# A change to a kernel

A Trainium2 kernel in Tile. Each change is traced through the code before it is run; then its result is given, and at the end why.

## The inputs

From the reference program:

~~~python
kernel_name = 'mk_adaln_d2_jaxref_r8_197e6f'
~~~

The reference program's inputs, by name, type and shape:

~~~text
L0_attn_x: float32 [16, 256, 128]
L0_attn_Wqkv: float32 [128, 384]
L0_attn_bqkv: float32 [384]
L0_attn_Wout: float32 [128, 128]
L0_attn_bout: float32 [128]
L0_attn_rel_emb: float32 [511, 8]
L0_ffn_router_w: float32 [128, 16]
L0_ffn_router_b: float32 [16]
L0_ffn_gate_up_proj: float32 [16, 128, 256]
L0_ffn_gate_up_bias: float32 [16, 256]
L0_ffn_down_proj: float32 [16, 128, 128]
L0_ffn_down_bias: float32 [16, 128]
L0_c: float32 [16, 128]
L0_wmod: float32 [128, 768]
L1_attn_Wk: float32 [128, 1024]
L1_attn_Wv: float32 [128, 1024]
L1_attn_Wo: float32 [1024, 128]
L1_attn_gate: float32 [16, 2]
L1_attn_freqs: float32 [16, 64]
L1_ffn_W_r: float32 [128, 128]
L1_ffn_W_k: float32 [128, 128]
L1_ffn_W_v: float32 [128, 128]
L1_ffn_mu_r: float32 [128]
L1_ffn_mu_k: float32 [128]
L1_c: float32 [16, 128]
L1_wmod: float32 [128, 768]
~~~

## The kernel

This version passes the check below.

~~~python
import math
from contextlib import ExitStack
import concourse.bass as bass
import concourse.tile as tile
from concourse import mybir
from concourse.bass import ts
from concourse.masks import make_identity
from concourse._compat import with_exitstack
F32 = mybir.dt.float32
AF = mybir.ActivationFunctionType
ALU = mybir.AluOpType
AX = mybir.AxisListType
ENG = mybir.EngineType
IN_ORDER = {ENG.PE, ENG.DVE, ENG.Activation, ENG.Pool}
P = 128
B, T, D = 16, 256, 128
NIT = T // P
NCH = B // 2
EPS = 1e-5
NH, DH = 16, 8
NU, NS = 2, 2
NR = NU * NS
ONES = 16
QSCALE = 1.0 / math.sqrt(DH)
ROUTED = (2, 7)
NE, TOPK = 16, 4
ALPHA, LIMIT = 1.702, 7.0
GONE = -3.0e38
HD = 1024
NJ = HD // P
PHASE = 10.0
ROUND = 12582912.0
TWO_PI = 2.0 * math.pi
TWO_PI_IN = 6.283185
PI_IN = 3.1415925
TWO_PI_HI = 6.28125
TWO_PI_LO = TWO_PI - TWO_PI_HI
@with_exitstack
def tile_adaln_two_layers(ctx: ExitStack, tc: tile.TileContext, a: dict, out: bass.AP):
    nc = tc.nc
    const = ctx.enter_context(tc.tile_pool(name="const", bufs=1))
    small = ctx.enter_context(tc.tile_pool(name="small", bufs=4))
    def load(name, shape, src):
        t = const.tile(shape, F32, tag=name, name=name)
        nc.sync.dma_start(t, src)
        return t
    ident = const.tile([P, P], F32, tag="ident", name="ident")
    make_identity(nc, ident)
    neg_half4 = const.tile([P, 4], F32, tag="neg_half4", name="neg_half4")
    nc.gpsimd.memset(neg_half4, -0.5)
    neg_half = neg_half4[:, 0:NIT]
    neg_one = const.tile([P, 4], F32, tag="neg_one", name="neg_one")
    nc.gpsimd.memset(neg_one, -1.0)
    half_pi = const.tile([P, 1], F32, tag="half_pi", name="half_pi")
    ramp = const.tile([P, NE], F32, tag="ramp", name="ramp")
    inv_sqrt_t = const.tile([P, NIT], F32, tag="inv_sqrt_t", name="inv_sqrt_t")
    def later_constants():
        nc.gpsimd.memset(half_pi, math.pi / 2)
        nc.gpsimd.iota(ramp, [[-1, NE]], base=NE, channel_multiplier=0, allow_small_or_imprecise_dtypes=True)
        nc.gpsimd.iota(inv_sqrt_t, [[P, NIT]], base=1, channel_multiplier=1, allow_small_or_imprecise_dtypes=True)
        nc.gpsimd.tensor_tensor(inv_sqrt_t, inv_sqrt_t, neg_half, ALU.pow)
    setup_pool = tc.tile_pool(name="setup", bufs=1, side="right")
    setup = setup_pool.__enter__()
    cT0 = setup.tile([P, B], F32, tag="cT0", name="cT0")
    nc.sync.dma_start(cT0, a["c0T"])
    wmod0 = setup.tile([P, 6 * D], F32, tag="wmod0", name="wmod0")
    nc.sync.dma_start(wmod0, a["wmod0"])
    x = []
    for b in range(B):
        t = const.tile([P, NIT, D], F32, tag=f"x{b}", name=f"x{b}")
        x.append(t)
    def load_x(b, queue=nc.sync):
        queue.dma_start(x[b], a["x"][b].rearrange("(i p) d -> p i d", p=P))
    load_x(0, nc.scalar)
    load_x(1, nc.scalar)
    wq = load("wq", [P, NU, P], a["wq"])
    wk = load("wk", [P, NU, P], a["wk"])
    wv = load("wv", [P, P], a["wv"])
    bq = load("bq", [P, NR], a["bq"])
    of_head = load("of_head", [P, NS], a["of_head"])
    bk = load("bk", [P, NU], a["bk"])
    rel = load("rel", [P, T], a["rel"])
    bv_col = load("bv_col", [P, 1], a["bv"])
    wout = load("wout", [P, D], a["wout"])
    bout_bc = load("bout_bc", [P, D], a["bout"].partition_broadcast(P))
    wr = load("wr", [P, NE], a["router_w"])
    br_bc = load("br_bc", [P, NE], a["router_b"].partition_broadcast(P))
    for b in range(2, B):
        load_x(b)
    freqs = load("freqs", [P, NJ], a["freqs"])
    gates = const.tile([P, NJ, 2], F32, tag="gates", name="gates")
    by_parity = a["gate"].rearrange("(j two) c -> two j c", two=2)
    for i in range(2):
        nc.sync.dma_start(gates[i * 64 : (i + 1) * 64], by_parity[i].partition_broadcast(64))
    wr_now = load("wr_now", [P, D], a["WrT"])
    wk_now = load("wk_now", [P, D], a["WkT"])
    w_v = load("w_v", [P, D], a["WvT"])
    mu_r = load("mu_r", [P, 1], a["mu_r"])
    mu_k = load("mu_k", [P, 1], a["mu_k"])
    def gated(dst, src, pool, tag):
        shape = list(dst.shape)
        sign = pool.tile(shape, F32, tag=f"{tag}_sign", name=f"{tag}_sign")
        nc.vector.tensor_scalar(sign, src, 0.0, 2.0, ALU.is_ge, ALU.mult)
        size = pool.tile(shape, F32, tag=f"{tag}_size", name=f"{tag}_size")
        nc.vector.scalar_tensor_tensor(size, sign, 1.0, src, ALU.subtract, ALU.mult)
        nc.vector.tensor_scalar(size, size, 0.25, None, ALU.max)
        nc.vector.scalar_tensor_tensor(dst, sign, 1.0, size, ALU.subtract, ALU.mult)
    mod = [const.tile([P, 6, B], F32, tag=f"mod{n}", name=f"mod{n}") for n in range(2)]
    gbT0, gaT1, gbT1 = (const.tile([P, B], F32, tag=nm, name=nm) for nm in ("gbT0", "gaT1", "gbT1"))
    ga0 = const.tile([P, B, D], F32, tag="ga0", name="ga0")
    def silu(n, c, pool):
        sig = pool.tile([P, B], F32, tag=f"silu_sig{n}", name=f"silu_sig{n}")
        nc.scalar.activation(sig, c, AF.Sigmoid)
        sc = pool.tile([P, B], F32, tag=f"silu{n}", name=f"silu{n}")
        nc.vector.tensor_mul(sc, c, sig)
        return sc
    def modulation(n, wmod, sc, ks, psum):
        pm = psum.tile([P, len(ks), B], F32, tag="m", name=f"pmod{n}_{ks[0]}")
        for i, k in enumerate(ks):
            nc.tensor.matmul(pm[:, i, :], wmod[:, ts(k, D)], sc, start=True, stop=True)
        nc.vector.tensor_copy(mod[n][:, ks[0] : ks[-1] + 1, :], pm)
        for k in (1, 4):
            if k in ks:
                nc.vector.tensor_scalar(mod[n][:, k, :], mod[n][:, k, :], 1.0, None, ALU.add)
    def figures(c, tag):
        stats = small.tile([P, 4, nc.vector.BN_STATS_DIM], F32, tag="stats", name=f"stats_{tag}_{c}")
        mv = small.tile([P, 4, nc.vector.BN_AGGR_DIM], F32, tag="mv", name=f"mv_{tag}_{c}")
        for i in range(4):
            nc.vector.bn_stats(stats[:, i, :], x[2 * c + i // 2][:, i % 2, :])
            nc.vector.bn_aggr(mv[:, i, :], stats[:, i, :])
        return mv
    def normalizer(c, mv, pool, tag):
        rstd = pool.tile([P, 4], F32, tag=f"rstd_{tag}", name=f"rstd_{tag}_{c}")
        nc.gpsimd.tensor_scalar(rstd, mv[:, :, 1], EPS, None, ALU.add)
        nc.gpsimd.tensor_tensor(rstd, rstd, neg_half4, ALU.pow)
        off = pool.tile([P, 4], F32, tag=f"mean_{tag}", name=f"mean_{tag}_{c}")
        nc.gpsimd.tensor_tensor(off, mv[:, :, 0], neg_one, ALU.mult)
        nc.gpsimd.tensor_tensor(off, off, rstd, ALU.mult)
        return rstd, off
    def normed(c, scale_off, pool, tag, place="hn3"):
        rstd, off = scale_off
        hn = pool.tile([P, 4, D], F32, tag=place, name=f"hn_{tag}_{c}")
        for i in range(4):
            nc.scalar.activation(
                hn[:, i, :],
                x[2 * c + i // 2][:, i % 2, :],
                AF.Identity,
                bias=off[:, i : i + 1],
                scale=rstd[:, i : i + 1],
            )
        return hn
    def turned(c, hn, psum, tag):
        pt = psum.tile([P, 4, P], F32, tag="m", name=f"pln_{tag}_{c}")
        for i in range(4):
            nc.tensor.transpose(pt[:, i, :], hn[:, i, :], ident)
        return pt
    def modulated(c, pt, shift, scale, dsts):
        for k in range(2):
            b = 2 * c + k
            nc.scalar.activation(
                dsts[k],
                pt[:, 2 * k : 2 * k + 2, :].rearrange("p i t -> p (i t)"),
                AF.Identity,
                bias=mod[1][:, shift, b : b + 1],
                scale=mod[1][:, scale, b : b + 1],
            )
    with ExitStack() as moe_scope:
        moe_in = moe_scope.enter_context(tc.tile_pool(name="moe_in", bufs=1))
        hT2 = [moe_in.tile([P, 2, T], F32, tag=f"hT2_{c}", name=f"hT2_{c}") for c in range(NCH)]
        def load_moe(name, shape, src):
            t = moe_in.tile(shape, F32, tag=name, name=name)
            nc.sync.dma_start(t, src)
            return t
        w_gu = load_moe("w_gu", [P, NE, 2 * D], a["gate_up"].rearrange("e h f -> h e f"))
        b_gu = load_moe("b_gu", [P, 2, NE], a["gate_up_b"])
        w_dn = load_moe("w_dn", [P, NE, D], a["down"].rearrange("e i h -> i e h"))
        b_dn = load_moe("b_dn", [NE, D], a["down_b"])
        logits = moe_in.tile([P, 4 * NCH, NE], F32, tag="logits", name="logits")
        scores_of = moe_in.tile([P, 4 * NCH, NE], F32, tag="scores", name="scores")
        score = [scores_of[:, 4 * c : 4 * c + 4, :] for c in range(NCH)]
        logit = [logits[:, 4 * c : 4 * c + 4, :] for c in range(NCH)]
        def route(c, rt):
            m = 4 * (c - ROUTED[ROUTED.index(c) - 1] if c != ROUTED[0] else c + 1)
            lg = logits[:, 4 * c + 4 - m : 4 * c + 4, :]
            shape = [P, m, NE]
            def tl(nm):
                return rt.tile([P, m, NE], F32, tag=f"rt_{nm}", name=f"rt_{nm}_{c}")
            def tl1(nm, k=0):
                return rt.tile([P, m], F32, tag=f"rt_{nm}", name=f"rt_{nm}_{c}_{k}")
            def wide(t):
                return t.unsqueeze(2).to_broadcast(shape)
            left, top = lg, None
            for k in range(TOPK):
                yield "late"
                most = tl1(f"most{min(k, 1)}", k)
                nc.vector.tensor_reduce(most, left, AX.X, ALU.max)
                top = top if k else most
                at = tl("at")
                nc.vector.tensor_tensor(at, left, wide(most), ALU.is_equal)
                nc.vector.tensor_tensor(at, at, ramp.unsqueeze(1).to_broadcast(shape), ALU.mult)
                yield "late"
                first = tl1("first", k)
                nc.vector.tensor_reduce(first, at, AX.X, ALU.max)
                nc.vector.tensor_tensor(at, at, wide(first), ALU.is_equal)
                yield "late"
                rest = tl("left")
                nc.vector.scalar_tensor_tensor(rest, at, GONE, left, ALU.mult, ALU.add)
                left = rest
            yield "late"
            chosen = tl("chosen")
            nc.vector.tensor_tensor(chosen, left, lg, ALU.not_equal)
            e = tl("exp")
            nc.vector.tensor_tensor(e, lg, wide(top), ALU.subtract)
            nc.scalar.activation(e, e, AF.Exp)
            nc.vector.tensor_tensor(e, e, chosen, ALU.mult)
            yield "late"
            total = tl1("total")
            nc.vector.tensor_reduce(total, e, AX.X, ALU.add)
            nc.vector.reciprocal(total, total)
            nc.vector.tensor_tensor(scores_of[:, 4 * c + 4 - m : 4 * c + 4, :], e, wide(total), ALU.mult)
        cross = moe_scope.enter_context(tc.tile_pool(name="cross", bufs=2))
        wide_pool = moe_scope.enter_context(tc.tile_pool(name="wide", bufs=3))
        dram = moe_scope.enter_context(tc.tile_pool(name="moe_dram", bufs=2, space=bass.MemoryType.DRAM))
        SOME = 4
        scTs, rows_, wide = {}, {}, {}
        def spread_scores(c, psum):
            psc = psum.tile([NE, 4, P], F32, tag="m", name=f"psc_{c}")
            for i in range(4):
                nc.tensor.transpose(psc[:, i, :], score[c][:, i, :], ident)
            scTs[c] = cross.tile([NE, 2 * T], F32, tag="scT", name=f"scT_{c}")
            nc.scalar.activation(scTs[c], psc.rearrange("e i t -> e (i t)"), AF.Copy, scale=1.0 / ALPHA)
            rows_[c] = dram.tile([NE, 2 * T], F32, tag="rows", name=f"scores_{c}")
            nc.sync.dma_start(rows_[c], scTs[c])
        def widened(q):
            c, h = divmod(q, NE // SOME)
            wide[q] = wide_pool.tile([P, SOME, 2 * T], F32, tag="wide", name=f"wide_{q}")
            nc.sync.dma_start(wide[q], rows_[c][h * SOME : (h + 1) * SOME, :].partition_broadcast(P))
        with ExitStack() as scope:
            ap = scope.enter_context(tc.tile_pool(name="attn", bufs=2))
            ap1 = scope.enter_context(tc.tile_pool(name="attn1", bufs=1))
            rt = scope.enter_context(tc.tile_pool(name="route", bufs=2))
            p_m = scope.enter_context(tc.tile_pool(name="pa_m", bufs=8, space=bass.MemoryType.PSUM))
            scope.enter_context(tc.manual_schedule(engines=IN_ORDER))
            home = {"psum": p_m}
            def bank(shape, nm):
                return home["psum"].tile(shape, F32, tag="m", name=nm)
            v_aug = [ap1.tile([P, 4, NH, 32], F32, tag=f"v_aug{i}", name=f"v_aug{i}") for i in range(2)]
            maxima = [ap1.tile([P, NIT, P], F32, tag=f"maxima{i}", name=f"maxima{i}") for i in range(3)]
            ga_bias = cross.tile([P, B, D], F32, tag="ga_bias", name="ga_bias", bufs=1)
            def filled(i):
                nc.gpsimd.memset(v_aug[i], 0.0)
                nc.gpsimd.memset(v_aug[i][:, :, :, DH : DH + 1], 1.0)
            sc0 = silu(0, cT0, setup)
            def rest_of_setup():
                modulation(0, wmod0, sc0, (3, 4, 5), p_m)
                pg = bank([B, D], "pgate")
                nc.tensor.matmul(pg, sc0, wmod0[:, ts(2, D)], start=True, stop=True)
                rows = setup.tile([B, D], F32, tag="rows", name="rows")
                gated(rows, pg, setup, "rows")
                there = dram.tile([B, D], F32, tag="ga_rows", name="ga_rows", bufs=1)
                nc.sync.dma_start(there, rows)
                nc.sync.dma_start(ga0, there.partition_broadcast(P))
                pb = bank([P, D], "pbias")
                nc.tensor.matmul(pb, bv_col.to_broadcast([P, P]), wout, start=True, stop=True)
                bias = ap1.tile([P, D], F32, tag="bias", name="bias")
                nc.vector.tensor_tensor(bias, pb, bout_bc, ALU.add)
                yield "late"
                gated(gbT0, mod[0][:, 5, :], setup, "gb0")
                for i in range(5):
                    yield "late"
                nc.gpsimd.tensor_scalar(b_dn, b_dn, ALPHA, None, ALU.mult)
                for q in range(4):
                    yield "late"
                    some = slice(4 * q, 4 * q + 4)
                    nc.gpsimd.tensor_tensor(
                        ga_bias[:, some, :], ga0[:, some, :], bias.unsqueeze(1).to_broadcast([P, 4, D]), ALU.mult
                    )
            qs, ks, outs = {}, {}, {}
            rounds = [(b, r) for b in range(B) for r in range(NR)]
            def scores(n):
                b, r = rounds[n]
                c, k = divmod(b, 2)
                s = [bank([P, NIT, T], f"s_{n}_{g}") for g in range(4)]
                for i in range(NIT):
                    for g in range(4):
                        rows_ = slice(32 * g, 32 * g + 32)
                        nc.tensor.matmul(
                            s[g][:, i, :],
                            qs[c][rows_, r, k, ts(i, P)],
                            ks[c][rows_, r // NS, k, :],
                            start=True,
                            stop=True,
                        )
                return s
            def row_maxima(n, s):
                mx = maxima[n % 3]
                for g in range(4):
                    nc.vector.tensor_reduce(mx[:, :, 32 * g + ONES], s[g], AX.X, ALU.max, negate=True)
                return mx
            def with_maxima(n, mx):
                b, r = rounds[n]
                c, k = divmod(b, 2)
                pm = bank([P, NIT, P], f"pmx_{n}")
                for i in range(NIT):
                    nc.tensor.transpose(pm[:, i, :], mx[:, i, :], ident)
                q2 = ap.tile([P, T], F32, tag="q2", name=f"q2_{n}")
                nc.vector.tensor_tensor(q2, qs[c][:, r, k, :], pm.rearrange("p i t -> p (i t)"), ALU.add)
                return q2
            def weights(n, q2):
                b, r = rounds[n]
                c, k = divmod(b, 2)
                e = ap.tile([P, 4, NIT, T], F32, tag="exp", name=f"exp_{n}")
                st = [bank([P, NIT, T], f"st_{n}_{g}") for g in range(4)]
                for i in range(NIT):
                    for g in range(4):
                        rows_ = slice(32 * g, 32 * g + 32)
                        nc.tensor.matmul(
                            st[g][:, i, :],
                            ks[c][rows_, r // NS, k, ts(i, P)],
                            q2[rows_, :],
                            start=True,
                            stop=True,
                        )
                for g in range(4):
                    nc.scalar.activation(e[:, g, :, :], st[g], AF.Exp, scale=QSCALE)
                return e
            def values(n, e):
                b, r = rounds[n]
                c, k = divmod(b, 2)
                u, s = divmod(r, NS)
                v_cols = v_aug[c % 2].rearrange("p i h x -> p i (h x)")
                at = 256 * u + 16 * s
                po = bank([P, T], f"po_{n}")
                for i in range(NIT):
                    for g in range(4):
                        nc.tensor.matmul(
                            po[32 * g : 32 * g + 32, :],
                            v_cols[:, 2 * k + i, at + 64 * g : at + 64 * g + 32],
                            e[:, g, i, :],
                            start=(i == 0),
                            stop=(i == NIT - 1),
                        )
                if r == 0:
                    outs[b] = cross.tile([P, NU, T], F32, tag="o", name=f"o_{b}")
                o = outs[b][:, u, :]
                if s == 0:
                    nc.scalar.copy(o, po)
                else:
                    upper = ap.tile([P, T], F32, tag="upper", name=f"upper_{n}")
                    nc.scalar.copy(upper, po)
                    nc.gpsimd.tensor_tensor(o, o, upper, ALU.add)
            def normalized(c, tag):
                stats = small.tile([P, 4, nc.vector.BN_STATS_DIM], F32, tag="stats", name=f"stats_{tag}_{c}")
                mv = small.tile([P, 4, nc.vector.BN_AGGR_DIM], F32, tag="mv", name=f"mv_{tag}_{c}")
                rstd = small.tile([P, 4], F32, tag="rstd", name=f"rstd_{tag}_{c}")
                hn = cross.tile([P, 4, D], F32, tag="hn4", name=f"hn_{tag}_{c}")
                for k in range(2):
                    for i in range(2 * k, 2 * k + 2):
                        nc.vector.bn_stats(stats[:, i, :], x[2 * c + k][:, i % 2, :])
                        nc.vector.bn_aggr(mv[:, i, :], stats[:, i, :])
                    half = rstd[:, 2 * k : 2 * k + 2]
                    nc.gpsimd.tensor_scalar(half, mv[:, 2 * k : 2 * k + 2, 1], EPS, None, ALU.add)
                    nc.gpsimd.tensor_tensor(half, half, neg_half, ALU.pow)
                    for i in range(2 * k, 2 * k + 2):
                        nc.gpsimd.tensor_scalar(
                            hn[:, i, :],
                            x[2 * c + k][:, i % 2, :],
                            mv[:, i, 0:1],
                            rstd[:, i : i + 1],
                            ALU.subtract,
                            ALU.mult,
                        )
                    yield "dve"
                return hn
            def scaled(c, hn, shift, scale, dst, tag):
                pt = bank([P, 4, P], f"pln_{tag}_{c}")
                for i in range(4):
                    nc.tensor.transpose(pt[:, i, :], hn[:, i, :], ident)
                for k in range(2):
                    b = 2 * c + k
                    nc.scalar.activation(
                        dst[:, k, :],
                        pt[:, 2 * k : 2 * k + 2, :].rearrange("p i t -> p (i t)"),
                        AF.Identity,
                        bias=mod[0][:, shift, b : b + 1],
                        scale=mod[0][:, scale, b : b + 1],
                    )
            def project(c):
                yield "dve"
                if c:
                    hn = yield from normalized(c, "a0")
                else:
                    f = normalizer(c, figures(c, "a0"), small, "a0")
                    hn = normed(c, f, cross, "a0", "hn4")
                    filled(0)
                    for t in maxima:
                        nc.gpsimd.memset(t, 0.0)
                yield "mid"
                hT = ap.tile([P, 2, T], F32, tag="hT", name=f"hT_{c}")
                h2 = hT.rearrange("p k t -> p (k t)")
                scaled(c, hn, 0, 1, hT, "a0")
                qx = ap.tile([P, NR, 2, T], F32, tag="qx", name=f"qx_{c}")
                kx = ap.tile([P, NU, 2, T], F32, tag="kx", name=f"kx_{c}")
                qs[c], ks[c] = qx, kx
                for u in range(NU):
                    yield "mid"
                    pq = bank([P, 2, T], f"pq_{c}_{u}")
                    nc.tensor.matmul(pq, wq[:, u, :], h2, start=True, stop=True)
                    for s in range(NS):
                        r = NS * u + s
                        nc.scalar.activation(
                            qx[:, r, :, :], pq, AF.Identity, bias=bq[:, r : r + 1], scale=of_head[:, s : s + 1]
                        )
                    yield "end"
                    pk = bank([P, 2, T], f"pk_{c}_{u}")
                    nc.tensor.matmul(pk, wk[:, u, :], h2, start=True, stop=True)
                    yield "take"
                    nc.vector.scalar_tensor_tensor(
                        kx[:, u, :, :],
                        pk,
                        bk[:, u : u + 1],
                        rel.unsqueeze(1).to_broadcast([P, 2, T]),
                        ALU.add,
                        ALU.add,
                    )
                yield "mid"
                pv = bank([P, 4, D], f"pv_{c}")
                for i in range(4):
                    nc.tensor.matmul(pv[:, i, :], h2[:, ts(i, P)], wv, start=True, stop=True)
                nc.scalar.copy(v_aug[c % 2][:, :, :, 0:DH], pv.rearrange("p i (h d) -> p i h d", d=DH))
            def attn_end(b):
                o = outs.pop(b)
                yield "end"
                pt = bank([P, NIT, NU, P], f"pot_{b}")
                for i in range(NIT):
                    for u in range(NU):
                        nc.tensor.transpose(pt[:, i, u, :], o[:, u, ts(i, P)], ident)
                yield "take"
                heads_ = pt.rearrange("p i u (h x) -> p i (u h) x", x=16)
                inv = small.tile([P, NIT, NH], F32, tag="inv", name=f"inv_{b}")
                nc.vector.reciprocal(inv, heads_[:, :, :, DH])
                on = cross.tile([P, NIT, NH, DH], F32, tag="heads", name=f"heads_{b}")
                nc.vector.tensor_tensor(
                    on, heads_[:, :, :, 0:DH], inv.unsqueeze(3).to_broadcast([P, NIT, NH, DH]), ALU.mult
                )
                yield "mid"
                pu = bank([P, NIT, P], f"pu_{b}")
                for i in range(NIT):
                    nc.tensor.transpose(pu[:, i, :], on[:, i, :, :].rearrange("p h d -> p (h d)"), ident)
                oT = cross.tile([P, NIT, P], F32, tag="oT", name=f"oT_{b}")
                nc.scalar.copy(oT, pu)
                yield "end"
                py = bank([P, NIT, D], f"py_{b}")
                for i in range(NIT):
                    nc.tensor.matmul(py[:, i, :], oT[:, i, :], wout, start=True, stop=True)
                yield "take"
                y = cross.tile([P, NIT, D], F32, tag="y", name=f"y_{b}")
                wide = [P, NIT, D]
                nc.vector.tensor_tensor(y, py, ga0[:, b, :].unsqueeze(1).to_broadcast(wide), ALU.mult)
                nc.gpsimd.tensor_tensor(x[b], x[b], ga_bias[:, b, :].unsqueeze(1).to_broadcast(wide), ALU.add)
                nc.gpsimd.tensor_tensor(x[b], x[b], y, ALU.add)
            def routed(c):
                pl = bank([P, 4, NE], f"pl_{c}")
                h2 = hT2[c].rearrange("p k t -> p (k t)")
                for i in range(4):
                    nc.tensor.matmul(pl[:, i, :], h2[:, ts(i, P)], wr, start=True, stop=True)
                return pl
            def with_bias(c, pl):
                nc.vector.tensor_tensor(logit[c], pl, br_bc.unsqueeze(1).to_broadcast([P, 4, NE]), ALU.add)
            def chunk_end(c):
                yield from attn_end(2 * c + 1)
                yield "dve"
                hn = yield from normalized(c, "f0")
                yield "mid"
                scaled(c, hn, 3, 4, hT2[c], "f0")
                yield "end"
                pl = routed(c)
                yield "take"
                with_bias(c, pl)
                if c in ROUTED:
                    start(route(c, rt), rank=2)
            tasks = []
            def start(steps, rank=1):
                tasks.append([next(steps), steps, rank])
                tasks.sort(key=lambda t: t[2])
            def take_step(place, all_of_them=False):
                for t in list(tasks):
                    if t[0] == place:
                        t[0] = next(t[1], None)
                        if t[0] is None:
                            tasks.remove(t)
                        if not all_of_them:
                            return
            start(project(0), rank=0)
            take_step("dve")
            modulation(0, wmod0, sc0, (0, 1), p_m)
            start(rest_of_setup(), rank=2)
            for place in ("mid", "mid", "end", "take"):
                take_step(place)
            filled(1)
            later_constants()
            def first_scores(c):
                yield "mid"
                spread_scores(c, p_m)
                if c == 0:
                    widened(0)
                    widened(1)
            q2s, es = {}, {}
            for n in range(len(rounds) + 2):
                if n < len(rounds):
                    if n % (2 * NR) == 0 and rounds[n][0] + 2 < B:
                        start(project(rounds[n][0] // 2 + 1), rank=0)
                    if n in (len(rounds) - NR, len(rounds) - NR + 1):
                        start(first_scores(n - (len(rounds) - NR)))
                    s = scores(n)
                    take_step("dve")
                    mx = row_maxima(n, s)
                else:
                    take_step("dve")
                if 1 <= n <= len(rounds):
                    es[n - 1] = weights(n - 1, q2s.pop(n - 1))
                if n >= 3 and rounds[n - 3][1] == NR - 1:
                    b = rounds[n - 3][0]
                    start(chunk_end(b // 2) if b % 2 else attn_end(b))
                if n >= 2:
                    values(n - 2, es.pop(n - 2))
                take_step("mid")
                take_step("end")
                take_step("take", True)
                if n < len(rounds):
                    q2s[n] = with_maxima(n, mx)
                take_step("late")
            take_step("take", True)
        setup_pool.__exit__(None, None, None)
        late = ctx.enter_context(tc.tile_pool(name="late", bufs=1, side="right"))
        lp = ctx.enter_context(tc.tile_pool(name="norm1", bufs=2, side="right"))
        fp = ctx.enter_context(tc.tile_pool(name="figures1", bufs=NCH, side="right"))
        def load_late(name, shape, src):
            t = late.tile(shape, F32, tag=name, name=name)
            nc.sync.dma_start(t, src)
            return t
        w_k1 = load_late("w_k1", [P, HD], a["Wk"])
        w_v1 = load_late("w_v1", [P, HD], a["Wv"])
        w_assoc = load_late("w_assoc", [P, NJ, D], a["Wo"].rearrange("(j p) f -> p j f", p=P))
        with ExitStack() as scope:
            mp = scope.enter_context(tc.tile_pool(name="moe", bufs=2))
            mp3 = scope.enter_context(tc.tile_pool(name="moe3", bufs=3))
            behind = scope.enter_context(tc.tile_pool(name="behind", bufs=2))
            p_g, p_u, p_acc, p_m = (
                scope.enter_context(tc.tile_pool(name=nm, bufs=n, space=bass.MemoryType.PSUM))
                for nm, n in (("pe_g", 3), ("pe_u", 2), ("pe_acc", 2), ("pe_m", 1))
            )
            scope.enter_context(tc.manual_schedule(engines=IN_ORDER))
            N = 2 * T
            accs, work = {}, {}
            def gate_up(n):
                c, e = divmod(n, NE)
                h2 = hT2[c].rearrange("p k t -> p (k t)")
                pg = p_g.tile([P, N], F32, tag="g", name=f"pg_{n}")
                nc.tensor.matmul(pg, w_gu[:, e, 0 : 2 * D : 2], h2, start=True, stop=True)
                pu = p_u.tile([P, N], F32, tag="u", name=f"pup_{n}")
                nc.tensor.matmul(pu, w_gu[:, e, 1 : 2 * D : 2], h2, start=True, stop=True)
                g = mp3.tile([P, N], F32, tag="g", name=f"g_{n}")
                nc.vector.tensor_scalar(g, pg, b_gu[:, 0, e : e + 1], LIMIT, ALU.add, ALU.min)
                u = mp3.tile([P, N], F32, tag="u", name=f"u_{n}", bufs=4)
                nc.scalar.activation(u, pu, AF.Identity, bias=b_gu[:, 1, e : e + 1])
                nc.scalar.activation(pg, g, AF.Silu, scale=ALPHA)
                nc.gpsimd.tensor_scalar(u, u, LIMIT, -LIMIT, ALU.min, ALU.max)
                work[n] = pg, u
            def act(n):
                c, e = divmod(n, NE)
                pg, u = work.pop(n)
                nc.vector.scalar_tensor_tensor(u, u, 1.0, pg, ALU.add, ALU.mult)
                nc.gpsimd.tensor_tensor(u, u, wide[n // SOME][:, n % SOME, :], ALU.mult)
                work[n] = u
            def down(n):
                c, e = divmod(n, NE)
                if e == 0:
                    accs[c] = p_acc.tile([P, N], F32, tag="acc", name=f"acc_{c}")
                    nc.tensor.matmul(accs[c], b_dn, scTs[c], start=True, stop=False)
                nc.tensor.matmul(accs[c], w_dn[:, e, :], work.pop(n), start=False, stop=(e == NE - 1))
            def chunk_end1(c):
                acc = accs.pop(c)
                o = mp.tile([P, 2, T], F32, tag="o", name=f"o_{c}")
                for k in range(2):
                    b = 2 * c + k
                    nc.scalar.activation(o[:, k, :], acc[:, ts(k, T)], AF.Identity, scale=gbT0[:, b : b + 1])
                return o
            def into_stream(c, o):
                pt = p_m.tile([P, 2, NIT, D], F32, tag="m", name=f"pmo_{c}")
                for k in range(2):
                    for i in range(NIT):
                        nc.tensor.transpose(pt[:, k, i, :], o[:, k, ts(i, P)], ident)
                for k in range(2):
                    b = 2 * c + k
                    nc.vector.tensor_tensor(x[b], pt[:, k], x[b], ALU.add)
            times = mp.tile([P, T], F32, tag="times", name="times", bufs=1)
            nc.gpsimd.iota(times, [[1, T]], base=0, channel_multiplier=0, allow_small_or_imprecise_dtypes=True)
            def prepare():
                cT1 = mp.tile([P, B], F32, tag="cT1", name="cT1", bufs=1)
                nc.sync.dma_start(cT1, a["c1T"])
                wmod1 = mp.tile([P, 6 * D], F32, tag="wmod1", name="wmod1", bufs=1)
                nc.sync.dma_start(wmod1, a["wmod1"])
                yield
                yield
                sc1 = silu(1, cT1, behind)
                yield
                modulation(1, wmod1, sc1, tuple(range(6)), p_m)
                yield
                gated(gaT1, mod[1][:, 2, :], behind, "ga1")
                yield
                gated(gbT1, mod[1][:, 5, :], behind, "gb1")
                yield
                for p in range(NJ // 2):
                    theta = mp.tile([P, 2, T], F32, tag="theta", name=f"theta{p}", bufs=1)
                    for k in range(2):
                        nc.scalar.activation(theta[:, k, :], times, AF.Copy, scale=freqs[:, 2 * p + k : 2 * p + k + 1])
                    yield
                    turns = mp.tile([P, 2, T], F32, tag="turns", name=f"turns{p}", bufs=1)
                    nc.scalar.activation(turns, theta, AF.Copy, bias=ROUND, scale=1.0 / TWO_PI)
                    yield
                    nc.scalar.activation(turns, turns, AF.Copy, bias=-ROUND)
                    yield
                    for part in (TWO_PI_HI, TWO_PI_LO):
                        nc.vector.scalar_tensor_tensor(theta, turns, -part, theta, ALU.mult, ALU.add)
                        yield
                    nc.vector.tensor_scalar(rotor[:, 2 * p : 2 * p + 2, 1, :], theta, PI_IN, -PI_IN, ALU.min, ALU.max)
                    yield
                for j in range(NJ):
                    for w, i in ((w_pos, 0), (w_assoc, 1)):
                        nc.scalar.activation(w[:, j, :], w_assoc[:, j, :], AF.Copy, scale=gates[:, j, i : i + 1])
                        yield
                for h in range(2):
                    nc.scalar.activation(w_k1[:, ts(h, 512)], w_k1[:, ts(h, 512)], AF.Copy, scale=PHASE / TWO_PI)
                    yield
                for w, mu, rest, t in ((wr_now, mu_r, rest_r, wr_before), (wk_now, mu_k, rest_k, wk_before)):
                    nc.gpsimd.tensor_scalar(rest, mu, -1.0, 1.0, ALU.mult, ALU.add)
                    yield
                    nc.scalar.activation(t, w, AF.Copy, scale=rest)
                    yield
                    nc.scalar.activation(w, w, AF.Copy, scale=mu)
                    yield
                tokens(0)
                yield
                pt = turned(0, hns.pop(0), p_m, "a1")
                yield
                into_tokens(0, pt)
            hTs, figs, hns = {}, {}, {}
            def tokens(c):
                hns[c] = normed(c, figs.pop(c), lp, "a1")
            def into_tokens(c, pt):
                hTs[c] = lp.tile([P, 2, T], F32, tag="hT3", name=f"hT3_{c}")
                modulated(c, pt, 0, 1, [hTs[c][:, k, :] for k in range(2)])
            def turn_rotor(j):
                cos, sin = rotor[:, j, 0, :], rotor[:, j, 1, :]
                nc.scalar.activation(cos, sin, AF.Abs)
                nc.scalar.activation(cos, cos, AF.Sin, bias=half_pi, scale=-1.0)
                nc.scalar.activation(sin, sin, AF.Sin)
            rotor = late.tile([P, NJ, 2, T], F32, tag="rotor", name="rotor")
            w_pos = late.tile([P, NJ, D], F32, tag="w_pos", name="w_pos")
            rest_r, rest_k = (late.tile([P, 1], F32, tag=f"rest_{n}", name=f"rest_{n}") for n in "rk")
            wr_before, wk_before = (late.tile([P, D], F32, tag=f"w{n}_before", name=f"w{n}_before") for n in "rk")
            ready = prepare()
            home.update(psum=p_m)
            def last_end():
                c = NCH - 1
                for place in attn_end(2 * c + 1):
                    yield
                    if place != "end":
                        yield
                mv = figures(c, "f0")
                yield
                f = normalizer(c, mv, small, "f0")
                yield
                yield
                hn = normed(c, f, lp, "f0")
                yield
                scaled(c, hn, 3, 4, hT2[c], "f0")
                yield
                yield
                pl = routed(c)
                yield
                with_bias(c, pl)
                yield from route(c, behind)
            tasks.append([None, last_end(), 1])
            def go_on():
                for t in tasks[:1]:
                    try:
                        next(t[1])
                    except StopIteration:
                        tasks.remove(t)
            total = NCH * NE
            for n in range(total + 4):
                if n < total:
                    gate_up(n)
                if 1 <= n <= total:
                    act(n - 1)
                if 3 <= n <= total + 2:
                    down(n - 3)
                c, e = divmod(n, NE)
                if e == 2 and c:
                    o = chunk_end1(c - 1)
                if e == 3 and c:
                    into_stream(c - 1, o)
                if e == 5 and c:
                    mv = figures(c - 1, "a1")
                if e == 7 and c:
                    figs[c - 1] = normalizer(c - 1, mv, fp, "a1")
                if e == 7 and 1 <= c < NCH - 1:
                    spread_scores(c + 1, p_m)
                if n % SOME == 0 and n + 2 * SOME < total:
                    widened(n // SOME + 2)
                if n >= 1:
                    go_on()
                if n > 2 * NE:
                    next(ready, None)
                if n == total:
                    assert next(ready, None) is None
                    turn_rotor(0)
                    turn_rotor(1)
    with ExitStack() as scope:
        hp = scope.enter_context(tc.tile_pool(name="holo", bufs=2))
        hp1 = scope.enter_context(tc.tile_pool(name="holo1", bufs=1))
        p_keep, ps_m, p_x, p_out, p_mem = (
            scope.enter_context(tc.tile_pool(name=nm, bufs=n, space=bass.MemoryType.PSUM))
            for nm, n in (("ph_keep", 1), ("ph_m", 2), ("ph_x", 1), ("ph_out", 1), ("ph_mem", 1))
        )
        scope.enter_context(tc.manual_schedule(engines=IN_ORDER))
        phasor = []
        for i in range(3):
            t = hp1.tile([P, 2, 2, T + 1], F32, tag=f"phasor{i}", name=f"phasor{i}")
            nc.gpsimd.memset(t[:, :, :, 0:1], 0.0)
            phasor.append(t)
        keep = p_keep.tile([P, 4, T], F32, tag="keep", name="keep")
        nc.vector.memset(keep, 1.0)
        nc.vector.memset(keep[:, :, 0:1], 0.0)
        both = [P, 2, 2, T]
        pos, work = {}, {}
        steps = [(c, j) for c in range(NCH) for j in range(NJ)]
        def projected(n):
            c, j = steps[n]
            hT = hTs[c].rearrange("p k t -> p (k t)")
            pk = ps_m.tile([P, 2 * T], F32, tag="m", name=f"pk1_{n}")
            pv = ps_m.tile([P, 2 * T], F32, tag="m", name=f"pv1_{n}")
            whole = hp.tile([P, 2 * T], F32, tag="whole", name=f"whole_{n}")
            v = hp.tile([P, 2, T], F32, tag="v", name=f"v_{n}")
            def keys():
                nc.tensor.matmul(pk, w_k1[:, ts(j, P)], hT, start=True, stop=True)
                nc.scalar.activation(whole, pk, AF.Copy, bias=ROUND)
            def values():
                nc.tensor.matmul(pv, w_v1[:, ts(j, P)], hT, start=True, stop=True)
                nc.scalar.copy(v.rearrange("p k t -> p (k t)"), pv)
            for part in (keys, values) if n else (values, keys):
                part()
            work[n] = {"pk": pk, "whole": whole, "v": v}
        def phases(n):
            w = work[n]
            off = hp.tile([P, 2, T], F32, tag="off", name=f"off_{n}")
            flat = off.rearrange("p k t -> p (k t)")
            nc.vector.scalar_tensor_tensor(flat, w["whole"], ROUND, w["pk"], ALU.subtract, ALU.subtract)
            cs = phasor[n % 3]
            nc.scalar.activation(cs[:, 1, :, 1:], off, AF.Sin, scale=-TWO_PI_IN)
            nc.scalar.activation(off, off, AF.Abs)
            nc.scalar.activation(cs[:, 0, :, 1:], off, AF.Sin, bias=half_pi, scale=-TWO_PI_IN)
        def rot(n):
            return rotor[:, steps[n][1], :, :].unsqueeze(2).to_broadcast(both)
        def binders(n):
            w = work[n]
            v2 = w["v"].unsqueeze(1).to_broadcast(both)
            for nm, bind in (("pos", rot(n)), ("assoc", phasor[n % 3][:, :, :, 0:T])):
                w[nm] = hp.tile(both, F32, tag=f"bound_{nm}", name=f"bound_{nm}_{n}")
                nc.gpsimd.tensor_tensor(w[nm], v2, bind, ALU.mult)
        def summed(n, nm, dst):
            nc.vector.tensor_tensor_scan(
                dst.rearrange("p s k t -> p (s k t)"),
                keep.rearrange("p s t -> p (s t)"),
                work[n][nm].rearrange("p s k t -> p (s k t)"),
                0.0,
                ALU.mult,
                ALU.add,
            )
        def out_project(n, i, w, m):
            c, j = steps[n]
            if c not in pos:
                pos[c] = p_out.tile([P, 2 * T], F32, tag="out", name=f"pout_{c}")
            for k in range(2):
                nc.tensor.matmul(
                    pos[c],
                    w[:, j, :],
                    m[:, k, :, :].rearrange("p k t -> p (k t)"),
                    start=(j == 0 and i == 0 and k == 0),
                    stop=(j == NJ - 1 and i == 1 and k == 1),
                )
        def gated_out(c):
            po = pos.pop(c)
            o = hp.tile([P, 2, T], F32, tag="oT3", name=f"oT3_{c}")
            for k in range(2):
                b = 2 * c + k
                nc.scalar.activation(o[:, k, :], po[:, ts(k, T)], AF.Identity, scale=gaT1[:, b : b + 1])
            return o
        def with_tokens_first(c, o, nm):
            pt = p_x.tile([P, 2, NIT, D], F32, tag="m", name=f"{nm}_{c}")
            for k in range(2):
                for i in range(NIT):
                    nc.tensor.transpose(pt[:, k, i, :], o[:, k, ts(i, P)], ident)
            return pt
        def into_stream(c, pt):
            for k in range(2):
                b = 2 * c + k
                for i in range(NIT):
                    nc.vector.scalar_tensor_tensor(
                        x[b][:, i, :], pt[:, k, i, :], inv_sqrt_t[:, i : i + 1], x[b][:, i, :], ALU.mult, ALU.add
                    )
        shifted = []
        for i in range(2):
            t = hp1.tile([P, 2, T + 1], F32, tag=f"shifted{i}", name=f"shifted{i}")
            nc.gpsimd.memset(t[:, :, 0:1], 0.0)
            shifted.append(t)
        mix = {}
        def mixed(c, w_now, w_before, nm):
            hz = shifted[c % 2]
            p = p_x.tile([P, 2, T], F32, tag="m", name=f"{nm}_{c}")
            nc.tensor.matmul(p, w_now, hz[:, :, 1:], start=True, stop=False)
            nc.tensor.matmul(p, w_before, hz[:, :, 0:T], start=False, stop=True)
            mix[c] = p
        def mix_spread(c):
            mix[c] = normalizer(c, mix[c], small, "f1")
        def mix_norm(c):
            mix[c] = normed(c, mix[c], hp, "f1", "hn_f1")
        def mix_tokens(c):
            hz = shifted[c % 2]
            modulated(c, mix[c], 3, 4, [hz[:, k, 1:] for k in range(2)])
        def mix_squares(c):
            ka = hp.tile([P, 2, T], F32, tag="ka", name=f"ka_{c}")
            nc.scalar.activation(ka, mix[c], AF.Relu)
            nc.scalar.activation(ka, ka, AF.Square)
            mix[c, "ka"] = ka
        def mix_sigmoid(c):
            r = hp.tile([P, 2, T], F32, tag="r", name=f"r_{c}")
            nc.scalar.activation(r, mix[c], AF.Sigmoid)
            mix[c, "r"] = r
        def mix_values(c):
            pv = p_x.tile([P, 2, T], F32, tag="m", name=f"pv2_{c}")
            nc.tensor.matmul(pv, w_v, mix.pop((c, "ka")), start=True, stop=True)
            mix[c] = pv
        def mix_gated(c):
            pv, r = mix[c], mix.pop((c, "r"))
            for k in range(2):
                b = 2 * c + k
                nc.vector.scalar_tensor_tensor(
                    r[:, k, :], pv[:, k, :], gbT1[:, b : b + 1], r[:, k, :], ALU.mult, ALU.mult
                )
            mix[c] = r
        def mix_out(c):
            pt = mix.pop(c)
            for k in range(2):
                b = 2 * c + k
                nc.vector.tensor_tensor(x[b], pt[:, k], x[b], ALU.add)
                nc.sync.dma_start(out[b].rearrange("(i p) d -> p i d", p=P), x[b])
        last = len(steps) - 1
        projected(0)
        phases(0)
        projected(1)
        phases(1)
        binders(0)
        for n in range(last + 12):
            c, j = divmod(n, NJ)
            now = c - 1 if 0 <= c - 1 < NCH and j >= 2 else None
            gone = c - 2 if 0 <= c - 2 < NCH and j <= 2 else None
            mixing = now is not None
            if n + 2 <= last:
                projected(n + 2)
            if j == 4 and c + 1 < NCH:
                into_tokens(c + 1, pt_tokens)
            if mixing and j == 5:
                mix_tokens(now)
            if mixing and j == 6:
                mix_squares(now)
            if mixing and j == 7:
                mix_sigmoid(now)
            if n <= last:
                mem = p_mem.tile(both, F32, tag="mem", name=f"mem_{n}")
                m_pos = hp.tile(both, F32, tag="m_pos", name=f"m_pos_{n}")
                m_assoc = hp.tile(both, F32, tag="sum_assoc", name=f"sum_assoc_{n}")
                work[n]["m"] = m_assoc
                if n:
                    summed(n, "assoc", m_assoc)
                summed(n, "pos", mem)
                nc.vector.tensor_tensor(m_pos, mem, rot(n), ALU.mult)
                if n == 0:
                    summed(n, "assoc", m_assoc)
            if mixing and j == 3:
                mix_spread(now)
            if 1 <= n <= last + 1:
                m = work.pop(n - 1)["m"]
                nc.gpsimd.tensor_tensor(m, m, phasor[(n - 1) % 3][:, :, :, 1:], ALU.mult)
            if n + 1 <= last:
                binders(n + 1)
            if 1 <= n <= last + 1:
                out_project(n - 1, 1, w_assoc, m)
                if j == 0:
                    o = gated_out(c - 1)
            if n + 2 <= last:
                phases(n + 2)
            if n + 2 < NJ:
                turn_rotor(n + 2)
            if n <= last:
                out_project(n, 0, w_pos, m_pos)
            if n == 1:
                mv = figures(NCH - 1, "a1")
            if n == 2:
                figs[NCH - 1] = normalizer(NCH - 1, mv, fp, "a1")
            if j == 0:
                if gone is not None:
                    mix_gated(gone)
                if 1 <= c <= NCH:
                    pho = with_tokens_first(c - 1, o, "pho")
            if j == 1:
                if 1 <= c <= NCH:
                    into_stream(c - 1, pho)
                if gone is not None:
                    mix[gone] = with_tokens_first(gone, mix[gone], "py2")
            if j == 2:
                if gone is not None:
                    mix_out(gone)
                if c + 1 < NCH:
                    tokens(c + 1)
                if mixing:
                    mix[now] = figures(now, "f1")
            if j == 3:
                if c + 1 < NCH:
                    pt_tokens = turned(c + 1, hns.pop(c + 1), p_x, "a1")
                if mixing:
                    mix_norm(now)
            if mixing and j == 4:
                mix[now] = turned(now, mix[now], p_x, "f1")
            if mixing and j == 5:
                mixed(now, wk_now, wk_before, "pk2")
            if mixing and j == 6:
                mixed(now, wr_now, wr_before, "pr2")
            if mixing and j == 7:
                mix_values(now)
def _layout(inputs):
    import numpy as np
    g = {k: np.asarray(v) for k, v in inputs.items()}
    f = np.float32
    def at_heads(v):
        o = np.zeros(v.shape[:-1] + (NU, 4, 32), f)
        v = v.reshape(v.shape[:-1] + (NU, NS, 4, DH))
        for s in range(NS):
            o[..., :, :, s * DH : (s + 1) * DH] = v[..., :, s, :, :]
        return o
    of_head = np.zeros((4, 32, NS), f)
    for s in range(NS):
        of_head[:, s * DH : (s + 1) * DH, s] = 1.0
    def paired(v):
        return v.reshape(v.shape[:-1] + (NU, NS, 4, DH)).swapaxes(-3, -2).reshape(v.shape)
    wqkv, bqkv = g["L0_attn_Wqkv"], g["L0_attn_bqkv"]
    bq = at_heads(bqkv[:D])
    bq = np.stack([np.where(of_head[None, :, :, s] > 0, bq, f(0)) for s in range(NS)], 1)
    bk = at_heads(bqkv[D : 2 * D])
    bk[..., ONES] = 1.0
    rel = np.zeros((4, 32, T), f)
    for s in range(NS):
        rel[:, s * DH : (s + 1) * DH, 1:] = g["L0_attn_rel_emb"][: T - 1].T[None]
    a = {
        "c0T": g["L0_c"].T,
        "wmod0": g["L0_wmod"],
        "x": g["L0_attn_x"],
        "wq": at_heads(wqkv[:, :D]).reshape(D, NU, P),
        "wk": at_heads(wqkv[:, D : 2 * D]).reshape(D, NU, P),
        "wv": paired(wqkv[:, 2 * D :]),
        "bq": bq.reshape(NR, P).T,
        "bk": bk.reshape(NU, P).T,
        "of_head": of_head.reshape(P, NS),
        "rel": rel.reshape(P, T),
        "bv": paired(bqkv[2 * D :])[:, None],
        "wout": paired(g["L0_attn_Wout"].T).T,
        "bout": g["L0_attn_bout"],
        "router_w": g["L0_ffn_router_w"],
        "router_b": g["L0_ffn_router_b"],
        "c1T": g["L1_c"].T,
        "wmod1": g["L1_wmod"],
        "freqs": g["L1_attn_freqs"].reshape(NJ, P).T,
        "gate_up": g["L0_ffn_gate_up_proj"],
        "gate_up_b": g["L0_ffn_gate_up_bias"].reshape(NE, D, 2).transpose(1, 2, 0),
        "down": g["L0_ffn_down_proj"],
        "down_b": g["L0_ffn_down_bias"],
        "Wk": g["L1_attn_Wk"],
        "Wv": g["L1_attn_Wv"],
        "Wo": g["L1_attn_Wo"],
        "gate": g["L1_attn_gate"],
        "WrT": g["L1_ffn_W_r"].T,
        "WkT": g["L1_ffn_W_k"].T,
        "WvT": g["L1_ffn_W_v"].T,
        "mu_r": g["L1_ffn_mu_r"][:, None],
        "mu_k": g["L1_ffn_mu_k"][:, None],
    }
    return {k: np.ascontiguousarray(v) for k, v in a.items()}
def kernel(**inputs):
    import concourse.bacc as _bacc
    import concourse.tile as _tile
    from concourse import mybir as _mybir
    from concourse.bass_utils import run_bass_kernel_spmd as _run
    nc = _bacc.Bacc("TRN2", target_bir_lowering=False, num_devices=1)
    arrays, args = {}, {}
    for name, v in _layout(inputs).items():
        arrays[f"in_{name}_dram"] = v
        args[name] = nc.dram_tensor(
            f"in_{name}_dram", v.shape, _mybir.dt.from_np(v.dtype), kind="ExternalInput"
        ).ap()
    out = nc.dram_tensor("out_0_dram", (B, T, D), F32, kind="ExternalOutput").ap()
    with _tile.TileContext(nc) as tc:
        tile_adaln_two_layers(tc, args, out)
    r = _run(nc, [arrays], core_ids=[0])
    return r.results[0]["out_0_dram"]
~~~

## The check

Each version is built for the chip and then run in the instruction-level simulator with its race detector on. The run must end, and the outputs must be finite and agree with the reference within bounds. A version can fail by a data race, a semaphore race, a deadlock, NaN or inf, wrong values, a read of memory that it has not written, or a refusal by the build. The simulator fills memory that was never written with NaN and refuses most reads of bytes that still belong to an earlier tile. Tile gives a tile its slot at its first write; tiles of one tag take their slots in the order in which the code first writes them, while other ready work may be reordered; a deadlock over slots is found when the kernel is built. The race detector takes semaphore waits and drains, with what follows from them, as order. Queue order serves between TensorE's matmuls and transposes, except in the row-tile case below; on another engine it does not order a compute instruction's write after an earlier compute instruction's read, whatever the distance. It also counts as data races, when nothing orders them, two engines on one PSUM bank and 32-partition quadrant, reads included; two matmuls from different row tiles of one tiling mode into one bank and quadrant; and two Pool instructions in which different Q7 cores both read or both write the same 16 partitions, the cores being counted from each operand's start partition. A wait on an engine's compute instruction covers its earlier compute instructions. Most reads of SBUF or PSUM bytes last written under another tensor's name are refused, padding included.

## Change 1, to the kernel above

~~~diff
--- before.py
+++ after.py
@@ -449,6 +449,7 @@
                     nc.tensor.transpose(pu[:, i, :], on[:, i, :, :].rearrange("p h d -> p (h d)"), ident)
                 oT = cross.tile([P, NIT, P], F32, tag="oT", name=f"oT_{b}")
                 nc.scalar.copy(oT, pu)
+                yield "late"
                 yield "end"
                 py = bank([P, NIT, D], f"py_{b}")
                 for i in range(NIT):
@@ -473,6 +474,7 @@
                 hn = yield from normalized(c, "f0")
                 yield "mid"
                 scaled(c, hn, 3, 4, hT2[c], "f0")
+                yield "late"
                 yield "end"
                 pl = routed(c)
                 yield "take"
~~~

### Trace

1. The diff, hunk by hunk.
 - Hunk 1: `attn_end` gains `yield "late"` after `nc.scalar.copy(oT, pu)`. The `oT` tile (tag `oT`, two slots) stays live across it; `pu` has been read. `last_end` also iterates this generator.
 - Hunk 2: `chunk_end` gains `yield "late"` after `scaled(...)` into `hT2[c]`. No new tile, operand or shape.

2. PSUM. Do the new pauses hold a bank? At hunk 1 the last reader of `pu` is issued; at hunk 2 both activations reading `pt` are issued. In the `take_step` loop `py` and `pl` are still taken at "end" and read at the same trip's `take_step("take", True)`. No bank is held longer.

3. Rules of the trips. Each trip takes one "dve", one "mid", one "end", all "take", then one "late". `tasks.sort(key=lambda t: t[2])` puts rank 1 (`attn_end`, `chunk_end`) ahead of rank 2 (`rest_of_setup`, `route`). The new yields therefore take "late" slots from rank 2.

4. `rest_of_setup`, the first trips. Ten "late" steps: trip 0 gates `gbT0`, trip 6 writes `ga_bias` for batches 0-3. A0 starts at trip 6, does "mid" at 7, takes late 7, and reads `ga_bias[:, 0]` at trip 8. The remaining quarters fall on 8, 9, 10, before batch 4 needs them (after trip 22). Closed by these numbers.

5. Steady state. `project` (rank 0) holds dve at phases 0-2 of each 8 trips, mid at 2-5, end at 3-4. C(k) starts at 8k+10, A(2k) at 8k+6.
 - Trip 14: C0 mid, late 14. Trip 15: A2 mid, late 15; C0 `py`, x[1] updated.
 - C0 dve at 19, 20, 21, mid at 22, late 22, `pl` at 23. Late 23 is C1, late 24 is A4.
 So from trip 22 on, phases 6, 7 and 0 lose their late slot.

6. Residual order and slots. Does `normalized(c, "f0")` still follow both updates? C1 reads x[2], x[3] at 27 and 28; they were updated at 16 and 24. `outs` tag `o`: A4 transposes at 22, and `o_6` is first written at 26. `oT`: C1 at 23 and A4 at 24 fill two slots; C1's is read at 24, A4's at 25, before a third. These hold.

7. `last_end`: place "late" adds two `go_on` trips. Chunk 7's scores are needed at n = 103, far beyond its roughly 40 steps.

8. `route(2)`. It starts when C2 finishes `with_bias`: C2 dve at 35-37, mid at 38, late 38, end and take at 39. It has 4·3+2 = 14 "late" yields, and only the 14th step writes `scores_of[:, 0:12, :]`.
 Late slots from 39: 39 C3, 40 A8, 41-45 route steps 1-5, 46 C3, 47 C4, 48 A10, 49-53 steps 6-10, 54 C4, 55 C5, 56 A12, 57 step 11.

9. From 56 no `project` runs (`rounds[n][0] + 2 < B` fails at b = 14).
 - 56: C5 end and take, now at "dve". 57: C5 dve; A12 finishes.
 - 58: C5 dve; C6 starts, its "end" runs, state "mid"; late is route step 12.
 - 59: C5 third dve, then mid; late goes to C5.
 - 60: `first_scores(0)` starts, sorted after C5 and C6; mid goes to C6; C5 finishes at end/take; late goes to C6.
 - 61: mid goes to `first_scores(0)`, which calls `spread_scores(0, p_m)`.

10. What has been written by then? Route has taken 12 of 14 steps. `nc.tensor.transpose(psc[:, i, :], score[c][:, i, :], ident)` reads `scores_of[:, 0:4, :]`, whose only writer for these columns is step 14, not before late 62. Nothing memsets `scores`. Without the new yields no other task yields "late" at this time, so route takes consecutive slots from about trip 38 and ends near 51, before 60.

11. Can Tile reorder the write ahead? `manual_schedule(engines=IN_ORDER)` keeps the code's order per engine, and dependencies come from traced accesses: the read is traced first, so the later write is ordered behind it. The transpose meets bytes never written, on every schedule.

12. Weighing: banks, `oT`, residual order and `ga_bias` hold. The starved `route(2)` is certain: chunk 0's scores are transposed at trip 61, before their first write. NaN would follow downstream, but the unwritten read is met first. The forecast is a refused read of unwritten memory.

Verdict before the run: it reads memory that it has not written, or goes out of bounds (chance of passing: 3 in 100).

### Result

The version produced NaN or inf.

~~~text
NonfiniteError: psc_0_4194 has 8192 nan elements, 100%
~~~

## Trying a fix

Steps 8 to 10 found it: `psc_0_4194` is the `psc_0` tile, and its 8192 elements are 16·4·128, all from the unwritten `scores_of` columns. A repair must let `route(2)` advance every trip beside the two added pauses; the shared "late" call does this for all tasks.

~~~diff
--- before.py
+++ after.py
@@ -532,5 +532,5 @@
                 if n < len(rounds):
                     q2s[n] = with_maxima(n, mx)
-                take_step("late")
+                take_step("late", True)
             take_step("take", True)
         setup_pool.__exit__(None, None, None)
~~~

Each task waiting at "late" now advances once per trip. `route(2)` starts at trip 39 and ends at 52, before `spread_scores(0, p_m)` at 61; both pauses stay. C6 ends at trip 65, so no task is left over. In `last_end`, `route(7)` ends at n = 32, before chunk 3's scores are read at 39, and `pl` is read at 18, before `into_stream` at 19 takes the single `p_m` bank. That narrow margin is the main risk. Chance of passing: 90 in 100.

The patched version passed the check.

The run confirms that the shared "late" call cures the fault with both pauses kept; the patched version was not run on a chip. It gives up the limit of one "late" step a trip, so a "late" step of `route` or `rest_of_setup` may fall in one trip with one of `attn_end` or `chunk_end`. `first_scores` still relies on trip counts alone to follow `route(2)`. The narrow `p_m` margin in `last_end` comes from the added pause in `attn_end`, not from the patch. The try's "must let `route(2)` advance every trip" is too strict: it is enough that the 14 steps of `route(2)` come before `spread_scores(0, p_m)`.

## Why change 1 failed

The deciding rule is Tile's: a read that precedes its only writer in program order gets no semaphore that makes it wait for that write. Before the change nothing but trip counts protected these lines: `route(2)` had trips 38-51 to itself, ahead of `spread_scores(0, p_m)`.

A chip would be harmed too (not run): the code orders the read first, so chunk 0 would take whatever SBUF held as its scores.

The trace in hindsight. The forecast was right as to cause: steps 8 to 10 decided it and hold on a recount.

Step 12 is false in "a refused read of unwritten memory": the read was let through, and the NaN was reported in the tile that it filled.

Step 7 is false in "roughly 40 steps". With the new pause `attn_end` gives `last_end` 10 yields, the part up to `with_bias` gives 7 and `route` gives 14: 31 yields, so 32 steps. Its deadline, "needed at n = 103", is true of chunk 7's scores but is not the first that `last_end` has to meet: `route(7)` writes columns 12:32, chunks 3 to 7, in its last step, and `spread_scores(3, p_m)` first reads some of them at n = 39. At one step a trip from n = 1 the 32 steps end in trip 32, so its conclusion that `last_end` is in time stands, with seven trips to spare, and the patched version passed with it.

To carry over. When a pause is added to a hand-scheduled generator, count who else uses that place and its rank. Then count the starved task's remaining steps against the trip in which its result is first read.
